# A change to a kernel

A Trainium2 kernel in Tile for eight cores. Each change is traced through the code before it is run; then its result is given, and at the end why.

## The inputs

From the reference program:

~~~python
kernel_name = 'mk_seq_postln_d1_jaxref_r8_49c300'
~~~

The reference program's inputs, by name, type and shape, before any split over the cores:

~~~text
L0_attn_x: bfloat16 [32, 256, 128]
L0_attn_wq: bfloat16 [128, 128]
L0_attn_wk: bfloat16 [128, 128]
L0_attn_wv: bfloat16 [128, 128]
L0_attn_wo: bfloat16 [128, 128]
L0_attn_bo: bfloat16 [128]
L0_ffn_w1_w: bfloat16 [512, 128]
L0_ffn_w1_s: bfloat16 [512]
L0_ffn_w2_w: bfloat16 [512, 128]
L0_ffn_w2_s: bfloat16 [512]
L0_ffn_h1_w: bfloat16 [512, 512]
L0_ffn_h1_s: bfloat16 [512]
L0_ffn_h2_w: bfloat16 [512, 512]
L0_ffn_h2_s: bfloat16 [512]
L0_ffn_w3_w: bfloat16 [128, 512]
L0_ffn_w3_s: bfloat16 [128]
~~~

## The kernel

This version passes the check below.

~~~python
import math
import numpy as np
import ml_dtypes
import concourse.bass as bass
import concourse.tile as tile
from concourse import mybir
from concourse.libnrt import ArmIdentity
from concourse.kernels.custom_comms.operand import get_peer_info
BF = mybir.dt.bfloat16
F32 = mybir.dt.float32
ALU = mybir.AluOpType
ACTF = mybir.ActivationFunctionType
ENG = mybir.EngineType
BRANCH = (ENG.PE, ENG.Activation, ENG.DVE, ENG.Pool, ENG.SP)
NB = 4
T = 256
H = 16
SHIFT = -10.0
DIAG = -14.0
EPS = 1e-5
REC_MIN, REC_MAX = 1e-33, 1e18
POOL_EMUL = (1, 3, 7)
POOL_EMUL_LAST = (1, 3)
def input_shard_spec():
    return {"L0_attn_x": (("core_a", "core_b", "hbm"), None, None)}
def _bf(a):
    return np.asarray(a, np.float32).astype(ml_dtypes.bfloat16)
def _slopes():
    start = 2 ** (-2 ** (-(math.log2(H) - 3)))
    return np.array([start * start ** i for i in range(H)], np.float32).astype(np.float64)
def _split(v):
    hi = _bf(v).astype(np.float64)
    return hi, _bf(np.asarray(v, np.float64) - hi).astype(np.float64)
def _tables():
    s = _slopes()
    pos = np.arange(128)
    fq = np.zeros((128, 2, T))
    fk = np.zeros((128, T))
    for r in range(8):
        b = 16 * r + 8
        fk[b:b + 2, 128:] = pos
        fk[b + 2:b + 4, 128:] = 1
        fk[b + 4:b + 6, :128] = pos - 128
        fk[b + 6:b + 8, :128] = 1
        for g in range(2):
            sh = s[8 * g + r]
            hi, lo = _split(sh)
            fq[b, g, :128], fq[b + 1, g, :128] = -hi, -lo
            fq[b + 2, g, :128], fq[b + 3, g, :128] = _split(sh * (pos - 128) + SHIFT)
            fq[b + 4, g, 128:], fq[b + 5, g, 128:] = hi, lo
            fq[b + 6, g, 128:], fq[b + 7, g, 128:] = _split(-sh * pos + SHIFT)
            fq[b + 6, g, :128] = fq[b + 2, g, 128:] = DIAG
    dist = np.abs(pos[:, None] - pos[None, :])
    e = np.exp(SHIFT - DIAG - s[None, :, None] * dist[:, None, :])
    return _bf(np.concatenate([fk, fq.reshape(128, -1)], 1)), _bf(e.reshape(128, -1))
def kernel(tc, ins, outs):
    nc = tc.nc
    out = outs[0]
    feat_np, e_np = _tables()
    feat_d = nc.inline_tensor(feat_np, name="feat_c")
    e_d = nc.inline_tensor(e_np, name="e_c")
    x = ins["L0_attn_x"]
    with tc.sbuf_pool(name="const", bufs=1) as cp, \
         tc.sbuf_pool(name="work", bufs=1) as wp, \
         tc.psum_pool(name="ps", bufs=1) as pp:
        def mm():
            return pp.tile([128, 512], F32, name="mm", tag="mm", bufs=2)
        def mmb(tag="mm"):
            return pp.tile([128, 1024], BF, name="mmb" + tag, tag=tag, bufs=2)
        def big():
            return pp.tile([128, 2, 512], F32, name="s", tag="s", bufs=2)
        sched = {ENG.PE, ENG.Activation, ENG.DVE, ENG.Pool, ENG.SP}
        ident = cp.tile([128, 128], BF, name="ident")
        mask = cp.tile([128, 8], F32, name="mask")
        wqkvo = cp.tile([128, 4, 128], BF, name="wqkvo")
        xt = cp.tile([128, 8, 128], BF, name="xt")
        feat = cp.tile([128, 3 * T], BF, name="feat")
        ecst = cp.tile([128, H, 128], BF, name="ecst")
        w1T = cp.tile([128, 512], BF, name="w1T")
        w2T = cp.tile([128, 512], BF, name="w2T")
        h1T = cp.tile([128, 4, 512], BF, name="h1T")
        h2T = cp.tile([128, 4, 512], BF, name="h2T")
        h2F = cp.tile([128, 4, 512], BF, name="h2F")
        w3T = cp.tile([128, 4, 128], BF, name="w3T")
        w3n = cp.tile([128, 4, 128], BF, name="w3n")
        wqT = cp.tile([128, H, 16], BF, name="wqT")
        wkT = cp.tile([128, H, 16], BF, name="wkT")
        wvT = cp.tile([128, 128], BF, name="wvT")
        woT = cp.tile([128, 128], BF, name="woT")
        vaug = cp.tile([128, 8, H, 9], BF, name="vaug")
        mhalf = cp.tile([128, 2], F32, name="mhalf")
        warm = cp.tile([128, 1], F32, name="warm")
        zeros = cp.tile([128, 512], BF, name="zeros")
        xb = cp.tile([128, 8, 128], F32, name="xb")
        xT = cp.tile([128, 1024], BF, name="xT")
        qs = cp.tile([128, NB, 2, T], BF, name="qs")
        ks = cp.tile([128, NB, 2, T], BF, name="ks")
        kblk = cp.tile([128, NB, 2, 8, T], BF, name="kblk")
        x1 = cp.tile([128, 8, 128], BF, name="x1")
        x1T = cp.tile([128, 1024], BF, name="x1T")
        y = [cp.tile([128, T], BF, name=f"y{b}") for b in range(NB)]
        every = [cp.tile([128, 8, T], BF, name=f"every{b}") for b in range(NB)]
        bo = cp.tile([128, 128], BF, name="bo")
        srow = {n: cp.tile([128, 512], BF, name=f"srow_{n}") for n in ("w1", "w2", "h2")}
        scol_raw = cp.tile([128, 2, 4], BF, name="scol_raw")
        scol = cp.tile([128, 2, 4], F32, name="scol")
        hA = [cp.tile([128, 4, T], BF, name=f"hA{b}") for b in range(NB)]
        hB = [cp.tile([128, 4, T], BF, name=f"hB{b}") for b in range(NB)]
        hC = [cp.tile([128, 4, T], BF, name=f"hC{b}") for b in range(NB)]
        s3 = cp.tile([128, 128], BF, name="s3")
        recs = cp.tile([128, NB, 2, H], F32, name="recs")
        okay = cp.tile([128, 128], BF, name="okay")
        ones = cp.tile([128, 1], BF, name="ones")
        count = cp.tile([1, 1], mybir.dt.int32, name="count")
        fq = feat[:, T:3 * T].rearrange("p (a c) -> p a c", a=2)
        fk = feat[:, 0:T]
        xr = x.rearrange("b (h p) d -> p (b h) d", p=128)
        er = e_d.rearrange("p (h c) -> p h c", h=H)
        def start():
            nc.sync.dma_start(out=xt[:, 0:2, :], in_=xr[:, 0:2, :])
            nc.scalar.dma_start(out=wqkvo[:, 1, :], in_=ins["L0_attn_wk"][:, :])
            nc.sync.dma_start(out=wqkvo[:, 0, :], in_=ins["L0_attn_wq"][:, :])
            nc.sync.dma_start(out=feat[:], in_=feat_d[:, :])
            nc.sync.dma_start(out=wqkvo[:, 2, :], in_=ins["L0_attn_wv"][:, :])
            nc.sync.dma_start(out=ecst[:, 0:8, :], in_=er[:, 0:8, :])
            nc.sync.dma_start(out=xt[:, 2:4, :], in_=xr[:, 2:4, :])
            nc.sync.dma_start(out=ecst[:, 8:16, :], in_=er[:, 8:16, :])
            nc.sync.dma_start(out=xt[:, 4:8, :], in_=xr[:, 4:8, :])
            nc.sync.dma_start(out=bo[:], in_=ins["L0_attn_bo"][None, :].broadcast_to([128, 128]))
            nc.sync.dma_start(out=wqkvo[:, 3, :], in_=ins["L0_attn_wo"][:, :])
            nc.vector.memset(zeros[:], 0.0)
            nc.vector.memset(warm[:], 0.0)
            nc.scalar.activation(out=warm[:], in_=warm[:], func=ACTF.Exp)
            nc.vector.memset(wkT[:], 0.0)
            nc.vector.memset(wqT[:], 0.0)
            nc.gpsimd.memset(ident[:], 0.0)
            nc.gpsimd.affine_select(out=ident[:], in_=ident[:], compare_op=ALU.not_equal, fill=1.0, base=0,
                                    pattern=[[-1, 128]], channel_multiplier=1)
            nc.gpsimd.memset(mask[:], 1.0)
            nc.gpsimd.affine_select(out=mask[:], in_=mask[:], compare_op=ALU.is_ge, fill=0.0, base=0,
                                    pattern=[[-16, 8]], channel_multiplier=1)
            nc.gpsimd.affine_select(out=mask[:], in_=mask[:], compare_op=ALU.is_ge, fill=0.0, base=15,
                                    pattern=[[16, 8]], channel_multiplier=-1)
            nc.vector.memset(kblk[:, 0, 1], 0.0)
            nc.gpsimd.memset(vaug[:, 0:2], 1.0)
            nc.gpsimd.memset(mhalf[:], -0.5)
            nc.gpsimd.memset(ones[:], 1.0)
            nc.gpsimd.memset(kblk[:, 1].bitcast(F32), 0.0)
            nc.gpsimd.memset(vaug[:, 2:8], 1.0)
            nc.gpsimd.memset(kblk[:, 2].bitcast(F32), 0.0)
            nc.gpsimd.memset(kblk[:, 3].bitcast(F32), 0.0)
        scale_loads = [(t[:], ins[f"L0_ffn_{n}_s"][None, :].broadcast_to([128, 512])) for n, t in srow.items()]
        scale_loads += [(scol_raw[:, i, :], ins[f"L0_ffn_{n}_s"].rearrange("(m p) -> p m", p=128)) for i, n in enumerate(("h1", "h2"))]
        scale_loads += [(s3[:], ins["L0_ffn_w3_s"][None, :].broadcast_to([128, 128]))]
        scale_loads += [(w3n[:], ins["L0_ffn_w3_w"].rearrange("o (k c) -> o k c", k=4))]
        scale_loads = [scale_loads[i] for i in (0, 1, 3, 4, 2, 5, 6)]
        def scales(n):
            for _ in range(n):
                o, i = scale_loads.pop(0)
                nc.sync.dma_start(out=o, in_=i)
        def scale_prep():
            nc.gpsimd.tensor_copy(out=scol[:], in_=scol_raw[:])
        def xb_prep(b):
            nc.gpsimd.tensor_tensor(out=xb[:, 2 * b:2 * b + 2, :], in0=xt[:, 2 * b:2 * b + 2, :],
                                    in1=bo[:][:, None, :].broadcast_to([128, 2, 128]), op=ALU.add)
        def fold(t, s, out=None):
            nc.gpsimd.tensor_tensor(out=t if out is None else out, in0=t, in1=s, op=ALU.mult)
        wload = [(w1T[:], ins["L0_ffn_w1_w"][:, :]), (w2T[:], ins["L0_ffn_w2_w"][:, :])]
        wload += [(t[:, k, :], ins[f"L0_ffn_{n}_w"][:, k * 128:(k + 1) * 128]) for t, n in ((h1T, "h1"), (h2T, "h2")) for k in range(4)]
        wfold = [(w1T[:], srow["w1"][:]), (w2T[:], srow["w2"][:])]
        wfold += [(h2T[:, k, :], srow["h2"][:], h2F[:, k, :]) for k in range(4)]
        def weight_loads(n):
            for _ in range(min(n, len(wload))):
                o, i = wload.pop(0)
                nc.sync.dma_start(out=o, in_=i, transpose=True)
        def weight_folds(n):
            for _ in range(min(n, len(wfold))):
                fold(*wfold.pop(0))
        def load_xT(b0, b1, copy):
            p = mmb()
            n = 2 * (b1 - b0)
            for i in range(n):
                nc.tensor.transpose(p[:, i * 128:(i + 1) * 128], xt[:, 2 * b0 + i, :], ident[:])
            copy(xT[:, b0 * T:b1 * T], p[:, 0:n * 128])
        def proj(b, wT, g0, g1):
            p = mm()
            for g in range(g0, g1):
                nc.tensor.matmul(p[:, (g - g0) * T:(g - g0 + 1) * T], lhsT=wT[:, 8 * g:8 * g + 8, :].rearrange("p a c -> p (a c)"),
                                 rhs=xT[:, b * T:(b + 1) * T], start=True, stop=True)
            return p[:, 0:(g1 - g0) * T].rearrange("p (a c) -> p a c", a=g1 - g0)
        def q_proj(b, g0=0, g1=2):
            p = proj(b, wqT, g0, g1)
            nc.vector.tensor_tensor(out=qs[:, b, g0:g1, :], in0=p, in1=fq[:, g0:g1, :], op=ALU.add)
        def k_proj(b, g0=0, g1=2):
            p = proj(b, wkT, g0, g1)
            nc.vector.tensor_tensor(out=ks[:, b, g0:g1, :], in0=p, in1=fk[:, None, :].broadcast_to([128, g1 - g0, T]), op=ALU.add)
        def k_mask(eng, b, r, g0=0, g1=2):
            eng.tensor_scalar(out=kblk[:, b, g0:g1, r, :], in0=ks[:, b, g0:g1, :], scalar1=mask[:, r:r + 1], scalar2=None, op0=ALU.mult)
        def k_spread(b, g0=0, g1=2, r0=0):
            for r in range(r0, 8):
                nc.sync.dma_start(out=kblk[16 * r:16 * r + 16, b, g0:g1, r, :], in_=ks[16 * r:16 * r + 16, b, g0:g1, :])
        def v_proj(b):
            p = mm()
            for i in range(2):
                nc.tensor.matmul(p[:, i * 128:(i + 1) * 128], lhsT=xT[:, b * T + i * 128:b * T + (i + 1) * 128], rhs=wvT[:], start=True, stop=True)
            nc.vector.tensor_copy(out=vaug[:, 2 * b:2 * b + 2, :, 0:8], in_=p[:, 0:256].rearrange("p (t h d) -> p t h d", t=2, d=8))
        probs = {}
        avs = {}
        def scores(n):
            b, hp = divmod(n, 8)
            g, r0 = hp // 4, 2 * (hp % 4)
            s = big()
            for u in range(2):
                for jb in range(2):
                    nc.tensor.matmul(s[:, u, jb * T:(jb + 1) * T], lhsT=kblk[:, b, g, r0 + u, jb * 128:(jb + 1) * 128],
                                     rhs=qs[:, b, g, :], start=True, stop=True)
            p = wp.tile([128, 2, 4, 128], BF, name="p", tag="p", bufs=5)
            if n == 0:
                for u in range(2):
                    nc.scalar.activation(out=p[:, u].rearrange("p b c -> p (b c)"), in_=s[:, u, :], func=ACTF.Exp)
            else:
                nc.scalar.activation(out=p[:].rearrange("p a b c -> p (a b c)"), in_=s[:].rearrange("p a b -> p (a b)"), func=ACTF.Exp)
            probs[n] = p
        def emul(n):
            hp = n % 8
            d = probs[n][:, :, 0:4:3, :]
            if hp in (POOL_EMUL if n < 24 else POOL_EMUL_LAST):
                for u in range(2):
                    nc.gpsimd.tensor_tensor(out=d[:, u], in0=d[:, u], in1=ecst[:, 2 * hp + u, :][:, None, :].broadcast_to([128, 2, 128]), op=ALU.mult)
            else:
                nc.vector.tensor_tensor(out=d, in0=d, in1=ecst[:, 2 * hp:2 * hp + 2, :][:, :, None, :].broadcast_to([128, 2, 2, 128]), op=ALU.mult)
        def av(n):
            b, hp = divmod(n, 8)
            if hp == 0:
                avs[b] = pp.tile([128, 2, H, 16], F32, name="av", tag="av", bufs=2)
            p = probs.pop(n)
            for u in range(2):
                h = 2 * hp + u
                for ib in range(2):
                    for jb in range(2):
                        nc.tensor.matmul(avs[b][:, ib, h, 0:9], lhsT=p[:, u, 2 * jb + ib, :], rhs=vaug[:, 2 * b + jb, h, :],
                                         start=(jb == 0), stop=(jb == 1))
        def layernorm_stats(r, n=2):
            st = wp.tile([128, 2, 6], F32, name="st", tag="st", bufs=4)
            mv = wp.tile([128, 2, 2], F32, name="mv", tag="mv", bufs=4)
            ve = wp.tile([128, 2], F32, name="ve", tag="ve", bufs=4)
            rs = wp.tile([128, 2], F32, name="rs", tag="rs", bufs=4)
            for i in range(n):
                nc.vector.bn_stats(out=st[:, i, :], in_=r[:, i, :])
            for i in range(n):
                nc.vector.bn_aggr(out=mv[:, i, :], in_=st[:, i, :])
            nc.vector.tensor_scalar(out=ve[:, 0:n], in0=mv[:, 0:n, 1], scalar1=EPS, scalar2=None, op0=ALU.add)
            nc.gpsimd.tensor_tensor(out=rs[:, 0:n], in0=ve[:, 0:n], in1=mhalf[:, 0:n], op=ALU.pow)
            return mv, rs
        def layernorm_apply(r, mv, rs, dst):
            for i in range(len(dst)):
                nc.vector.tensor_scalar(out=dst[i], in0=r[:, i, :], scalar1=mv[:, i, 0:1], scalar2=rs[:, i:i + 1],
                                        op0=ALU.subtract, op1=ALU.mult)
        fin = {}
        def fin_norm(b):
            a = avs.pop(b)
            rec = recs[:, b]
            at = wp.tile([128, 2, H, 8], BF, name="at", tag="at", bufs=2)
            nc.vector.reciprocal(out=rec, in_=a[:, :, :, 8])
            nc.vector.tensor_tensor(out=at[:], in0=a[:, :, :, 0:8], in1=rec[:, :, :, None].broadcast_to([128, 2, H, 8]), op=ALU.mult)
            fin[b] = at
        def fin_transpose(b, tag="mm"):
            at = fin.pop(b)
            pt = mmb(tag)
            for i in range(2):
                nc.tensor.transpose(pt[:, i * 128:(i + 1) * 128], at[:, i, :, :].rearrange("p h d -> p (h d)"), ident[:])
            atT = wp.tile([128, 256], BF, name="atT", tag="atT", bufs=2)
            nc.vector.tensor_copy(out=atT[:], in_=pt[:, 0:256])
            fin[b] = atT
        def fin_out(b):
            atT = fin.pop(b)
            po = pp.tile([128, 512], F32, name="po", tag="av", bufs=2)
            for i in range(2):
                o = po[:, i * 128:(i + 1) * 128]
                nc.tensor.matmul(o, lhsT=atT[:, i * 128:(i + 1) * 128], rhs=woT[:], start=True, stop=True)
            r = wp.tile([128, 2, 128], F32, name="r", tag="r", bufs=2)
            nc.vector.tensor_tensor(out=r[:], in0=po[:, 0:256].rearrange("p (a c) -> p a c", a=2), in1=xb[:, 2 * b:2 * b + 2, :], op=ALU.add)
            fin[b] = (r, *layernorm_stats(r))
        def fin_apply(b):
            r, mv, rs = fin.pop(b)
            layernorm_apply(r, mv, rs, [x1[:, 2 * b + i, :] for i in range(2)])
        def fin_x1T(b, tag="mm"):
            p = mmb(tag)
            for i in range(2):
                nc.tensor.transpose(p[:, i * 128:(i + 1) * 128], x1[:, 2 * b + i, :], ident[:])
            nc.vector.tensor_copy(out=x1T[:, b * T:(b + 1) * T].rearrange("p (i c) -> p i c", i=2), in_=p[:, 0:256].rearrange("p (c i) -> p i c", i=2))
        def glu_half(b, half, tag="mm"):
            xc = x1T[:, b * T:(b + 1) * T]
            t = wp.tile([128, 512], F32, name="gt", tag="gt", bufs=3)
            a = wp.tile([128, 512], F32, name="ga", tag="ga", bufs=2)
            u = []
            def mms(wT):
                u.append(pp.tile([128, 512], F32, name=f"u{tag}", tag=tag, bufs=2))
                for m in range(2):
                    mc = (2 * half + m) * 128
                    nc.tensor.matmul(u[-1][:, m * T:(m + 1) * T], lhsT=wT[:, mc:mc + 128], rhs=xc, start=True, stop=True)
            def gate():
                mms(w1T)
                nc.scalar.activation(out=t[:], in_=u[0][:], func=ACTF.Tanh, scale=0.5)
            def value():
                mms(w2T)
            def finish():
                nc.vector.scalar_tensor_tensor(out=a[:], in0=t[:], scalar=1.0, in1=u[0][:], op0=ALU.add, op1=ALU.mult)
                nc.vector.scalar_tensor_tensor(out=hA[b][:, 2 * half:2 * half + 2, :].rearrange("p a c -> p (a c)"), in0=u[1][:], scalar=0.5,
                                               in1=a[:], op0=ALU.mult, op1=ALU.mult)
            return gate, value, finish
        def glu_now(b, half, tag="mm"):
            for f in glu_half(b, half, tag):
                f()
        def gelu(scale, hn, o, c0, c1):
            w = c1 - c0
            if scale is None:
                nc.scalar.activation(out=hn[:, :, c0:c1], in_=o.rearrange("p (m c) -> p m c", c=w), func=ACTF.Gelu)
            else:
                for m in range(4):
                    nc.scalar.activation(out=hn[:, m, c0:c1], in_=o[:, m * w:(m + 1) * w], func=ACTF.Gelu, scale=scale[:, m:m + 1])
        layers = {(0, False): (hA, hB, h1T, scol[:, 0, :]), (1, False): (hB, hC, h2T, scol[:, 1, :]), (1, True): (hB, hC, h2F, None)}
        def dense(b, layer, between={}, folded=False):
            dense_act(b, layer, dense_mm(b, layer, big(), between, folded), folded)
        def dense_act(b, layer, uf, folded=False):
            _, dst, _, scale = layers[layer, folded]
            gelu(scale, dst[b], uf, 0, T)
        def dense_mm(b, layer, u, between={}, folded=False):
            src, dst, wT, scale = layers[layer, folded]
            uf = u[:].rearrange("p a c -> p (a c)")
            for m in range(4):
                for k in range(4):
                    nc.tensor.matmul(uf[:, m * T:(m + 1) * T], lhsT=wT[:, k, m * 128:(m + 1) * 128],
                                     rhs=src[b][:, k, :], start=(k == 0), stop=(k == 3))
                for f in between.get(m, ()):
                    f()
            return uf
        def dense_pair(b, layer, c):
            src, dst, wT, scale = layers[layer, False]
            u = mm()
            for i in range(2):
                m = 2 * c + i
                for k in range(4):
                    nc.tensor.matmul(u[:, i * T:(i + 1) * T], lhsT=wT[:, k, m * 128:(m + 1) * 128], rhs=src[b][:, k, :], start=(k == 0), stop=(k == 3))
                nc.scalar.activation(out=dst[b][:, m, :], in_=u[:, i * T:(i + 1) * T], func=ACTF.Gelu, scale=scale[:, m:m + 1])
        def dense_part(b, layer, c, tag):
            src, dst, wT, scale = layers[layer, True]
            u = pp.tile([128, 512], F32, name=f"u{tag}", tag=tag, bufs=2)
            for m in range(4):
                for k in range(4):
                    nc.tensor.matmul(u[:, m * 128:(m + 1) * 128], lhsT=wT[:, k, m * 128:(m + 1) * 128],
                                     rhs=src[b][:, k, c * 128:(c + 1) * 128], start=(k == 0), stop=(k == 3))
            gelu(scale, dst[b], u[:], c * 128, (c + 1) * 128)
        def last(b, part=(0, 1), tag="av"):
            h = hC[b]
            u = pp.tile([128, 512], F32, name="ul" + tag, tag=tag, bufs=2)
            n = len(part)
            for c, i in enumerate(part):
                o = u[:, c * 128:(c + 1) * 128]
                nc.tensor.matmul(o, lhsT=x1T[:, b * T + i * 128:b * T + (i + 1) * 128], rhs=ident[:], start=True, stop=False)
                for k in range(4):
                    nc.tensor.matmul(o, lhsT=h[:, k, i * 128:(i + 1) * 128], rhs=w3T[:, k, :], start=False, stop=(k == 3))
            r = u[:, 0:n * 128].rearrange("p (a c) -> p a c", a=n)
            st = layernorm_stats(r, n)
            return lambda: layernorm_apply(r, *st, [y[b][:, i * 128:(i + 1) * 128] for i in part])
        def range_test():
            f = recs[:].rearrange("p b i h -> p (b i h)")
            t = wp.tile([128, 128], F32, name="tst")
            nc.vector.tensor_scalar(out=t[:], in0=f, scalar1=REC_MIN, scalar2=None, op0=ALU.is_ge)
            nc.vector.scalar_tensor_tensor(out=okay[:], in0=f, scalar=REC_MAX, in1=t[:], op0=ALU.is_le, op1=ALU.mult)
        def range_count(tag):
            c = pp.tile([128, 512], F32, name="cnt", tag=tag, bufs=2)
            nc.tensor.matmul(c[0:1, 0:128], lhsT=ones[:], rhs=okay[:], start=True, stop=True)
            nc.vector.tensor_reduce(out=count[:], in_=c[0:1, 0:128], op=ALU.min, axis=mybir.AxisListType.X)
        def safe_attention():
            dist = wp.tile([128, 128], F32, name="dist")
            slope = wp.tile([128, H], F32, name="slope")
            nc.gpsimd.iota(dist[:], pattern=[[1, 128]], base=0, channel_multiplier=-1, allow_small_or_imprecise_dtypes=True)
            nc.vector.scalar_tensor_tensor(out=dist[:], in0=dist[:], scalar=-1.0, in1=dist[:], op0=ALU.mult, op1=ALU.max)
            for h, v in enumerate(_slopes()):
                nc.gpsimd.memset(slope[:, h:h + 1], -float(v))
            with tc.For_i(0, NB) as b:
                sel = bass.ds(b, 1)
                a = pp.tile([128, 2, H, 16], F32, name="av", tag="av", bufs=2)
                for g in range(2):
                    with tc.For_i(0, 8) as r:
                        s = mm()
                        bias = wp.tile([128, 128], F32, name="bias")
                        z = wp.tile([128, 4, 128], F32, name="z")
                        m = wp.tile([128, 2], F32, name="m")
                        p = wp.tile([128, 4, 128], BF, name="pn")
                        pT = wp.tile([128, 2, 2, 128], BF, name="pT")
                        for ib in range(2):
                            nc.tensor.matmul(s[:, ib * T:(ib + 1) * T], lhsT=qs[:, sel, g, ib * 128:(ib + 1) * 128].rearrange("p a c -> p (a c)"),
                                             rhs=kblk[:, sel, g, bass.ds(r, 1), :].rearrange("p a b c -> p (a b c)"), start=True, stop=True)
                        s4 = s[:].rearrange("p (a c) -> p a c", c=128)
                        z2 = z[:].rearrange("p (a c) d -> p a (c d)", a=2)
                        nc.vector.tensor_scalar(out=bias[:], in0=dist[:], scalar1=slope[:, bass.ds(8 * g + r, 1)], scalar2=SHIFT - DIAG,
                                                op0=ALU.mult, op1=ALU.add)
                        nc.vector.tensor_tensor(out=z[:, 0:4:3, :], in0=s4[:, 0:4:3, :], in1=bias[:][:, None, :].broadcast_to([128, 2, 128]), op=ALU.add)
                        nc.vector.tensor_copy(out=z[:, 1:3, :], in_=s4[:, 1:3, :])
                        nc.vector.tensor_reduce(out=m[:], in_=z2, op=ALU.max, axis=mybir.AxisListType.X)
                        nc.vector.tensor_tensor(out=z2, in0=z2, in1=m[:][:, :, None].broadcast_to([128, 2, T]), op=ALU.subtract)
                        nc.scalar.activation(out=p[:], in_=z[:], func=ACTF.Exp)
                        t = mmb()
                        for ib in range(2):
                            for jb in range(2):
                                nc.tensor.transpose(t[:, (2 * jb + ib) * 128:(2 * jb + ib + 1) * 128], p[:, 2 * ib + jb, :], ident[:])
                        nc.vector.tensor_copy(out=pT[:].rearrange("p a b c -> p (a b c)"), in_=t[:, 0:512])
                        for ib in range(2):
                            for jb in range(2):
                                nc.tensor.matmul(a[:, ib, bass.ds(8 * g + r, 1), 0:9].rearrange("p a c -> p (a c)"), lhsT=pT[:, jb, ib, :],
                                                 rhs=vaug[:, bass.ds(2 * b + jb, 1), bass.ds(8 * g + r, 1), :].rearrange("p a b c -> p (a b c)"),
                                                 start=(jb == 0), stop=(jb == 1))
                rec = wp.tile([128, 2, H], F32, name="rec")
                at = wp.tile([128, 2, H, 8], BF, name="at", tag="at", bufs=2)
                nc.vector.reciprocal(out=rec[:], in_=a[:, :, :, 8])
                nc.vector.tensor_tensor(out=at[:], in0=a[:, :, :, 0:8], in1=rec[:][:, :, :, None].broadcast_to([128, 2, H, 8]), op=ALU.mult)
                fin[0] = at
                fin_transpose(0)
                atT = fin.pop(0)
                po = pp.tile([128, 512], F32, name="po", tag="av", bufs=2)
                for i in range(2):
                    nc.tensor.matmul(po[:, i * 128:(i + 1) * 128], lhsT=atT[:, i * 128:(i + 1) * 128], rhs=woT[:], start=True, stop=True)
                res = wp.tile([128, 2, 128], F32, name="r", tag="r", bufs=2)
                nc.vector.tensor_tensor(out=res[:], in0=po[:, 0:256].rearrange("p (a c) -> p a c", a=2), in1=xb[:, bass.ds(2 * b, 2), :], op=ALU.add)
                x1b = wp.tile([128, 2, 128], BF, name="x1b")
                layernorm_apply(res, *layernorm_stats(res), [x1b[:, i, :] for i in range(2)])
                nc.vector.tensor_copy(out=x1[:, bass.ds(2 * b, 2), :], in_=x1b[:])
                pt = mmb()
                for i in range(2):
                    nc.tensor.transpose(pt[:, i * 128:(i + 1) * 128], x1b[:, i, :], ident[:])
                nc.vector.tensor_copy(out=x1T[:, bass.ds(b * T, T)].rearrange("p (i c) -> p i c", i=2), in_=pt[:, 0:256].rearrange("p (c i) -> p i c", i=2))
        arms = [ArmIdentity(k, n=256) for k in range(256)]
        home = {(a.node_id_4, a.logical): a for a in arms}
        outr = out.rearrange("(r b) (p i) d -> b p r (i d)", r=8, i=2)
        def route(arm, rank):
            base = arm.logical - arm.logical % 8
            src = home[(arm.node_id_4, base + rank)]
            return get_peer_info(src.pa, home[(arm.node_id_4, base)].pa)
        def send(cc, b):
            for arm in tc.SwitchCoreId([ENG.Pool, ENG.SP], n=256):
                rank = arm.logical % 8
                if rank:
                    to = route(arm, rank)
                    cc.remote_dma(every[b][:, rank, :], y[b][:], remote_sem=cc.sems[b], pid=to.peer_pid,
                                  routing_id=to.peer_routing_id, dma_engine_mask=to.peer_dma_mask)
                else:
                    nc.sync.dma_start(out=outr[b, :, 0, :], in_=y[b][:])
                    total = sum(route(arm, r).peer_dma_mask.bit_count() for r in range(1, 8))
                    cc.wait_inc(cc.sems[b], total, acquire=[every[b][:]])
                    nc.sync.dma_start(out=outr[b, :, 1:8, :], in_=every[b][:, 1:8, :])
        with tc.manual_schedule(engines=sched):
            start()
            def warmup(n):
                d = big()
                for _ in range(n):
                    nc.tensor.matmul(d[:, 0, :], lhsT=zeros[:, 0:128], rhs=zeros[:], start=True, stop=True)
            def pair(w):
                return w[:, 0:8, :].rearrange("p a c -> p (a c)"), w[:, 8:16, :].rearrange("p a c -> p (a c)")
            warmup(5)
            load_xT(0, 1, lambda o, i: nc.scalar.copy(out=o, in_=i))
            pw = mmb()
            nc.tensor.transpose(pw[:, 0:128], wqkvo[:, 1, :], ident[:])
            nc.tensor.transpose(pw[:, 128:256], wqkvo[:, 0, :], ident[:])
            nc.vector.tensor_copy(out=wkT[:, :, 0:8], in_=pw[:, 0:128].rearrange("p (h d) -> p h d", d=8))
            nc.vector.tensor_scalar(out=wqT[:, :, 0:8], in0=pw[:, 128:256].rearrange("p (h d) -> p h d", d=8),
                                    scalar1=1.0 / math.sqrt(8.0), scalar2=None, op0=ALU.mult)
            warmup(1)
            k_proj(0, 0, 1)
            pq = mm()
            nc.tensor.matmul(pq[:, 0:T], lhsT=pair(wqT)[0], rhs=xT[:, 0:T], start=True, stop=False)
            nc.tensor.matmul(pq[:, 0:T], lhsT=ident[:], rhs=fq[:, 0, :], start=False, stop=True)
            nc.scalar.copy(out=qs[:, 0, 0, :], in_=pq[:, 0:T])
            for r in range(2):
                k_mask(nc.vector, 0, r, 0, 1)
            warmup(1)
            k_proj(0, 1, 2)
            k_spread(0, 1, 2, 2)
            scores(0)
            for r in range(2, 6):
                k_mask(nc.vector, 0, r, 0, 1)
            pv = mmb()
            nc.tensor.transpose(pv[:, 0:128], wqkvo[:, 2, :], ident[:])
            nc.vector.tensor_copy(out=wvT[:], in_=pv[:, 0:128])
            scores(1)
            for r in range(6, 8):
                k_mask(nc.vector, 0, r, 0, 1)
            load_xT(1, 2, lambda o, i: nc.vector.tensor_copy(out=o, in_=i))
            v_proj(0)
            q_proj(0, 1, 2)
            for r in range(2):
                k_mask(nc.vector, 0, r, 1, 2)
            emul(0)
            slots = {n: [] for n in range(8 * NB)}
            def at(n, *fs):
                slots[n].extend(fs)
            late = {n: [] for n in range(8 * NB)}
            vcopy = lambda o, i: nc.vector.tensor_copy(out=o, in_=i)
            def wo_prep():
                po = mmb()
                nc.tensor.transpose(po[:, 0:128], wqkvo[:, 3, :], ident[:])
                nc.vector.tensor_copy(out=woT[:], in_=po[:, 0:128])
            def w3_prep():
                p3 = mmb("av")
                for k in range(4):
                    nc.tensor.transpose(p3[:, k * 128:(k + 1) * 128], w3n[:, k, :], ident[:])
                nc.vector.tensor_tensor(out=w3T[:], in0=p3[:, 0:512].rearrange("p (k c) -> p k c", k=4),
                                        in1=s3[:][:, None, :].broadcast_to([128, 4, 128]), op=ALU.mult)
            at(2, lambda: k_proj(1, 0, 1))
            at(3, lambda: k_proj(1, 1, 2), lambda: k_spread(1), lambda: weight_loads(2), lambda: scales(2))
            at(4, lambda: q_proj(1, 0, 1))
            at(5, lambda: q_proj(1, 1, 2))
            at(6, lambda: v_proj(1))
            at(7, lambda: load_xT(2, 3, vcopy))
            for b in (1, 2):
                n = 8 * b
                at(n, lambda b=b: k_proj(b + 1, 0, 1))
                at(n + 1, lambda b=b: k_proj(b + 1, 1, 2), lambda b=b: k_spread(b + 1), lambda b=b: (weight_loads(3), scales(2)) if b == 1 else (weight_loads(99), scales(3)))
                at(n + 2, lambda b=b: fin_norm(b - 1), lambda b=b: q_proj(b + 1, 0, 1))
                at(n + 3, lambda b=b: q_proj(b + 1, 1, 2))
                at(n + 4, lambda b=b: fin_transpose(b - 1))
                at(n + 5, lambda b=b: fin_out(b - 1))
                at(n + 6, lambda b=b: v_proj(b + 1))
                at(n + 8, lambda b=b: fin_apply(b - 1))
                at(n + 9, lambda b=b: fin_x1T(b - 1))
            at(10, wo_prep)
            at(12, lambda: load_xT(3, 4, vcopy))
            g00, g01, g10, g11 = glu_half(0, 0), glu_half(0, 1), glu_half(1, 0), glu_half(1, 1)
            early = {n: [] for n in range(8 * NB)}
            for n, g in ((23, g00), (26, g01), (29, g10)):
                early[n].append(g[0])
                at(n, g[1])
                at(n + 1, g[2])
            at(26, lambda: fin_norm(2))
            at(28, lambda: fin_transpose(2))
            at(29, lambda: fin_out(2))
            at(31, lambda: fin_apply(2))
            late[5].append(lambda: xb_prep(0))
            late[12] += [lambda: xb_prep(1)]
            late[13] += [lambda: weight_folds(1)]
            late[20] += [lambda: weight_folds(1), scale_prep]
            late[22] += [lambda: xb_prep(2)]
            late[30] += [lambda: xb_prep(3)]
            for n in range(2, 8 * NB):
                for f in early[n]:
                    f()
                scores(n)
                if n >= 3:
                    av(n - 3)
                for f in slots[n]:
                    f()
                emul(n - 1)
                for f in late[n]:
                    f()
            emul(31)
            av(29)
            g11[0]()
            av(30)
            dense(0, 0, {0: [g11[1]], 2: [lambda: av(31)]})
            g11[2]()
            fin_norm(3)
            fin_x1T(2)
            weight_folds(99)
            g20, g21, g30, g31 = glu_half(2, 0), glu_half(2, 1), glu_half(3, 0), glu_half(3, 1)
            dense(1, 0, {1: [lambda: fin_transpose(3, "av")], 3: [g20[0], g20[1]]})
            range_test()
            u = big()
            u0 = dense_mm(0, 1, u, {0: [lambda: fin_out(3), g20[2]], 1: [w3_prep], 3: [lambda: range_count("av")]})
            fin_apply(3)
            with tc.collective(replica_groups=[list(range(8))], shared_outs=[e[:] for e in every], sems=NB) as cc:
                cc.wait_entry_barrier(synchronizes=[])
                good = nc.values_load(count[0:1, 0:1], engines=BRANCH, skip_runtime_bounds_check_because="it is only compared with 128")
                with tc.If(good < 128, preferred_fallthrough_block=False):
                    safe_attention()
                    for b in range(2):
                        glu_now(b, 0)
                        glu_now(b, 1)
                    glu_now(2, 0)
                    for m in range(2):
                        dense_pair(0, 0, m)
                    for m in range(2):
                        dense_pair(1, 0, m)
                    dense_mm(0, 1, u)
                dense_act(0, 1, u0)
                fin_x1T(3, "av")
                g21[0]()
                g21[1]()
                g21[2]()
                dense(1, 1)
                dense(2, 0, {1: [g30[0], g30[1]]})
                g30[2]()
                ln0 = last(0)
                ln0()
                send(cc, 0)
                g31[0]()
                g31[1]()
                g31[2]()
                dense(2, 1, folded=True)
                ln1 = last(1)
                dense(3, 0)
                ln1()
                send(cc, 1)
                dense_part(3, 1, 0, "mm")
                ln2 = last(2)
                dense_part(3, 1, 1, "mm")
                ln2()
                send(cc, 2)
                ln3a = last(3, (0,), "av")
                ln3b = last(3, (1,), "mm")
                ln3a()
                ln3b()
                send(cc, 3)
~~~

## The check

Each version is built for the chip and then run in the instruction-level simulator with its race detector on. The run must end, and the outputs must be finite and agree with the reference within bounds. A version can fail by a data race, a semaphore race, a deadlock, NaN or inf, wrong values, a read of memory that it has not written, or a refusal by the build. The simulator fills memory that was never written with NaN and refuses most reads of bytes that still belong to an earlier tile. Tile gives a tile its slot at its first write; tiles of one tag take their slots in the order in which the code first writes them, while other ready work may be reordered; a deadlock over slots is found when the kernel is built.

## Change 1, to the kernel above

~~~diff
--- before.py
+++ after.py
@@ -20,7 +20,7 @@
 EPS = 1e-5
 REC_MIN, REC_MAX = 1e-33, 1e18
 POOL_EMUL = (1, 3, 7)
-POOL_EMUL_LAST = (1, 3)
+POOL_EMUL_LAST = (1, 3, 5)
 def input_shard_spec():
     return {"L0_attn_x": (("core_a", "core_b", "hbm"), None, None)}
 def _bf(a):
@@ -528,14 +528,14 @@
             at(12, lambda: load_xT(3, 4, vcopy))
             g00, g01, g10, g11 = glu_half(0, 0), glu_half(0, 1), glu_half(1, 0), glu_half(1, 1)
             early = {n: [] for n in range(8 * NB)}
-            for n, g in ((23, g00), (26, g01), (29, g10)):
+            for n, g in ((22, g00), (24, g01), (27, g10)):
                 early[n].append(g[0])
                 at(n, g[1])
                 at(n + 1, g[2])
-            at(26, lambda: fin_norm(2))
-            at(28, lambda: fin_transpose(2))
-            at(29, lambda: fin_out(2))
-            at(31, lambda: fin_apply(2))
+            late[26].append(lambda: fin_norm(2))
+            late[28].append(lambda: fin_transpose(2))
+            late[29].append(lambda: fin_out(2))
+            late[31].append(lambda: fin_apply(2))
             late[5].append(lambda: xb_prep(0))
             late[12] += [lambda: xb_prep(1)]
             late[13] += [lambda: weight_folds(1)]
~~~

### Trace

1. Hunks in order.
 - `POOL_EMUL_LAST` gains 5: for n ≥ 24, `emul(29)` (hp = 5) moves from DVE to Pool. It touches the `p` tiles and `ecst`.
 - The GLU tuple changes from 23/26/29 to 22/24/27. Gate goes to `early[n]`, value to `slots[n]`, finish to `slots[n+1]`. It touches PSUM tag `mm` (2 slots), `gt`, `ga` and `hA`.
 - `fin_norm(2)`, `fin_transpose(2)`, `fin_out(2)` and `fin_apply(2)` move from `slots` to `late` at the same n. They touch tags `av`, `mm` and `r`.

2. Pool emul: is `emul(29)` legal on Pool? It runs in trip n = 30. `nc.gpsimd.tensor_tensor` takes `d[:, u]` (SBUF `p`) and `ecst[:, 2 * hp + u, :]`, indices 10 and 11, loaded by `er[:, 8:16, :]`. No PSUM is involved, so the rule in the Trainium skill's PSUM page that GpSimd cannot touch PSUM is respected. `av(29)` follows `emul(31)` in the code and reads the same tile `probs[29]`, so Tile orders it. `p` has 5 buffers: at n = 31 tiles 28 to 31 are live, so 4 are used.

3. Inputs of the moved GLU halves: are they ready? g00 reads x1T block 0 and w1T/w2T. `fin_x1T(0)` sits at slot 17, the folds of w1T and w2T at `late[13]` and `late[20]`; all precede `early[22]`. g10 at 27 reads block 1, which `fin_x1T(1)` writes at slot 25. Data order in the code is sound.

4. Tag `mm`, trip 22. `early[22]`: gate g00 takes slot A for u[0]. `slots[22]` was first filled by the b loop with `v_proj(b + 1)` (n + 6 = 22, b = 2), then with the value of g00. `v_proj(3)` takes slot B and frees it through its own `vector.tensor_copy` into `vaug`. The value matmuls then want a slot: A is held until finish at 23, B comes free after a copy already issued. Slots come from a free pool, so B serves. Trip 23: finish reads u[0], then u[1], and frees both. No stall for ever here, only a wait.

5. Tag `mm`, trips 24 and 25. `early[24]`: gate g01 takes A. `slots[24]` = [`fin_apply(1)`, value g01]; value takes B. Neither A nor B is released before finish g01, which reads `u[0][:]` and `u[1][:]`. `slots[25]`: the b loop ran first and appended `fin_x1T(1)` (n + 9 = 25), and the GLU loop appended finish g01 after it. So the list is [`fin_x1T(1)`, finish g01].

6. What does `fin_x1T(1)` need? Its default is `tag="mm"`, so `p = mmb(tag)` is a third `mm` tile, while `bufs=2`. Its first write is a PE transpose, which must wait for A or B. Then `nc.vector.tensor_copy(out=x1T[...], in_=p[...])` on DVE waits for those transposes. The two `scalar_tensor_tensor` ops that free A and B come behind that copy on DVE.

7. Could DVE take finish g01 before the copy? The body lies in `tc.manual_schedule(engines=sched)`, and `sched` names PE, Activation, DVE, Pool and SP, so DVE is among the engines held to written order. The Trainium skill's PSUM page says VectorE's queue is strict FIFO, so a blocked copy holds everything after it. The cycle is: transpose waits for slot, slot waits for finish, finish waits behind copy, copy waits for transpose. Reordering would break it, but the manual schedule is there to exclude that; the body of `manual_schedule` is not printed.

8. How did the old numbers avoid it? g00 gate/value at 23, finish in `slots[24]`, `fin_x1T(1)` in `slots[25]`; g01 only began at 26 and finished at 27, before `fin_transpose(2)` at 28. At no point was a third `mm` tile asked for between a value and its finish.

9. Remaining places. g10: gate and value at 27, finish in `slots[28]`, and `fin_transpose(2)` is now in `late[28]`, after finish; closed. `avs[3]` is first written by `av(24)` at n = 27; `fin_norm(2)` at `late[26]` releases `avs[2]` before it, while po1 was freed after slot 21; closed. `fin_out(2)` at `late[29]` follows `late[22]`'s `xb_prep(2)`, and `fin_apply(2)` at `late[31]` precedes `fin_x1T(2)`.

10. Weighing: one fault stands, the `mm` slot cycle at trip 25, certain when DVE follows the written order. It is met while slots are being allotted, so the build should report a deadlock before any run. The doubt left is whether the scheduler may lift finish g01 over the copy. The forecast is D.

Verdict before the run: it deadlocks (chance of passing: 8 in 100).

### Result

The version deadlocked.

~~~text
concourse.bass_interp.DeadlockException: Deadlock detected!
Tile mmbmm_841 (needed by I-842, InstMatmult from kernel.py::290) is waiting for a slot of tag 'mm' of pool 'ps' (bufs=2); all of that tag's slots are held by umm_800, umm_821.
If the tiles on a line above must be live at the same time, raise bufs= for their tag or give some of them another tag.
Core 0, ins I-843, InstMatmult from kernel.py::290 deadlocked waiting for instruction I-842, InstMatmult from kernel.py::290 to start in instruction I-843
Core 0, ins I-844, InstTensorCopy from kernel.py::291 deadlocked waiting for instruction I-842, InstMatmult from kernel.py::290 to complete in instruction I-844
Core 0, ins I-844, InstTensorCopy from kernel.py::291 deadlocked waiting for instruction I-843, InstMatmult from kernel.py::290 to complete in instruction I-844
Core 0, ins I-845, InstTensorScalarPtr from kernel.py::308 deadlocked waiting for instruction I-844, InstTensorCopy from kernel.py::291 to start in instruction I-845
Core 0, ins I-846, InstTensorScalarPtr from kernel.py::309 deadlocked waiting for instruction I-845, InstTensorScalarPtr from kernel.py::308 to complete in instruction I-846
Core 0, ins I-847, InstTensorTensor from kernel.py::231 deadlocked waiting for instruction I-846, InstTensorScalarPtr from kernel.py::309 to start in instruction I-847
Core 0, ins I-849, InstMatmult from kernel.py::215 deadlocked waiting for instruction I-843, InstMatmult from kernel.py::290 to start in instruction I-849
Core 0, ins I-850, InstMatmult from kernel.py::215 deadlocked waiting for instruction I-849, InstMatmult from kernel.py::215 to start in instruction I-850
Core 0, ins I-851, InstMatmult from kernel.py::215 deadlocked waiting for instruction I-849, InstMatmult from kernel.py::215 to start in instruction I-851
Core 0, ins I-851, InstMatmult from kernel.py::215 deadlocked waiting for instruction I-850, InstMat
~~~

## Trying a fix

Steps 5 to 7 found it: `mmbmm_841` is `fin_x1T(1)`'s tile, `umm_800` and `umm_821` are g01's gate and value, and I-845/I-846 are the finish behind copy I-844. The value must follow `fin_x1T(1)`; trip 25 does that and remains earlier than the original 26.

~~~diff
--- before.py
+++ after.py
@@ -529,5 +529,5 @@
             g00, g01, g10, g11 = glu_half(0, 0), glu_half(0, 1), glu_half(1, 0), glu_half(1, 1)
             early = {n: [] for n in range(8 * NB)}
-            for n, g in ((22, g00), (24, g01), (27, g10)):
+            for n, g in ((22, g00), (25, g01), (27, g10)):
                 early[n].append(g[0])
                 at(n, g[1])
~~~

At trip 25 the gate holds one `mm` slot, `fin_x1T(1)` uses the other and its copy frees it, then the value takes it. The finish falls in `slots[26]`, before g10's gate in `early[27]`; g10's finish precedes `fin_transpose(2)` in `late[28]`. Tag `av` has room, since `fin_norm(2)` precedes `av(24)`. The remaining risk is a fault in the moved `late` calls that the early deadlock hid; their order in the code shows none. Chance of passing: 93 in 100.

The patched version passed the check.

The pass confirms that moving g01 to trip 25 removes the slot cycle, and that no second fault stood behind it in this check; the patched version was not run on a chip. The patch cures the fault. It gives up one of g01's two trips of advance and keeps the rest of the change. "The value must follow `fin_x1T(1)`" is too strong: finish g01 ahead of `fin_x1T(1)` would also free the slots.

## Why change 1 failed

The deciding rule comes from the code and the message: a slot of tag `mm` is freed only when the accesses of its tile are done, and DVE keeps the written order here. An instruction that needs a further tile's data, such as the copy in `fin_x1T(1)`, therefore may not stand on DVE ahead of the instructions that free the slot which that tile waits for.

The passing kernel has the same `fin_x1T(1)` at trip 25, but g00 finished at 24 and g01 began at 26, so both slots were free for it.

On a chip. The build stops while the instructions are being ordered, so no program exists and nothing reaches a chip.

The trace in hindsight. The forecast of the trace was right. Steps 5 to 7 decided it, and they hold. Step 7 rested on the unprinted body of `manual_schedule`; the message settles it, since I-845 waits for I-844 to start. The doubt in step 10, whether finish could be lifted over the copy, is closed by the same line. The failing version did not test the places closed in step 9. The patched version keeps those moves and passed, so they stand for this check.

To carry over. When a change moves the trips at which tiles of one tag are taken and freed in a hand-ordered schedule, list for each trip the callbacks in the order they were appended, and find where a further tile of that tag is requested while all its slots are held. Such a request may wait, but none of the instructions that free the slot it waits for may be queued behind, or depend on, an instruction that waits for that tile.
